# A change to a kernel

A Trainium2 kernel in Tile for eight cores. Each change is traced through the code before it is run; then its result is given, and at the end why.

## The inputs

From the reference program:

~~~python
kernel_name = 'mk_flamingo_gated_d1_seqx_r4_3d3011'
~~~

The reference program's inputs, by name, type and shape, before any split over the cores:

~~~text
x: bfloat16 [4, 512, 512]
ctx_1024: bfloat16 [4, 512, 256]
g_xattn: bfloat16 [1]
g_ffn: bfloat16 [1]
L0_xattn_in_proj_w: bfloat16 [512, 256]
L0_xattn_conv_w: bfloat16 [512, 4]
L0_xattn_conv_b: bfloat16 [512]
L0_xattn_x_proj_w: bfloat16 [48, 512]
L0_xattn_dt_proj_w: bfloat16 [512, 16]
L0_xattn_dt_proj_b: bfloat16 [512]
L0_xattn_A_log: bfloat16 [512, 16]
L0_xattn_D: bfloat16 [512]
L0_ffn_Wr: bfloat16 [32, 512]
L0_ffn_U: bfloat16 [32, 512, 16]
L0_ffn_V: bfloat16 [32, 16, 512]
L0_ffn_attr: bfloat16 [32, 32]
L0_ffn_Wa: bfloat16 [1, 32]
~~~

## The kernel

This version passes the check below. Lines that stand in the diff are not repeated here, as marked.

~~~python
import functools
from concourse import bass, mybir
from concourse.libnrt import (
    TRN2_NUM_CORES_PER_NODE,
    PhysicalAddress,
    get_dma_mask_from_physical,
    logical_to_physical_core_id,
)
from concourse.masks import make_identity
from concourse.kernels.custom_comms.operand import DstId, remote_transfer
F32 = mybir.dt.float32
BF = mybir.dt.bfloat16
ALU = mybir.AluOpType
AF = mybir.ActivationFunctionType
NODE = TRN2_NUM_CORES_PER_NODE
# ... lines 16 to 27 stand in the diff
        if mask >> e & 1 and m < k:
            out |= 1 << e
            m += 1
    assert m == k, (mask, k)
    return out
@functools.cache
def _plan(node_id_4):
    phys_of = [logical_to_physical_core_id(lg, node_id_4, trn_type="TRN2") for lg in range(NODE)]
    progs = {}
    for lg, ps in enumerate(phys_of):
        base = lg - lg % 8
        rank = lg % 8
        me, mate, root = ps, phys_of[base + (rank ^ 1)], phys_of[base]
        m_mate = get_dma_mask_from_physical(ps, mate)
        e_mate = _engines(m_mate, 8)
        e_self = _engines(get_dma_mask_from_physical(ps, ps) & ~e_mate, 8)
        e_root = _engines(get_dma_mask_from_physical(ps, root), 8)
# ... lines 45 to 382 stand in the diff
~~~

## The check

Each version is built for the chip and then run in the instruction-level simulator with its race detector on. The run must end, and the outputs must be finite and agree with the reference within bounds. A version can fail by a data race, a semaphore race, a deadlock, NaN or inf, wrong values, a read of memory that it has not written, or a refusal by the build. The simulator fills memory that was never written with NaN and refuses most reads of bytes that still belong to an earlier tile. Tile gives a tile its slot at its first write; tiles of one tag take their slots in the order in which the code first writes them, while other ready work may be reordered; a deadlock over slots is found when the kernel is built.

## Change 1, to the kernel above

~~~diff
--- before.py
+++ after.py
@@ -16,12 +16,19 @@
 L = 512
 CH = 256
 NCH = L // CH
+TB = CH // 2
+LB = CH // 128
 N = 16
-BLK = 128
-NPOOL = 26
 def input_shard_spec():
     b = ("core_a", "core_b")
-    return {"x": (b, None, None), "ctx_1024": (b, None, None)}
+    return {
+        "x": (b, None, None),
+        "ctx_1024": (b, None, None),
+        "L0_xattn_dt_proj_w": ("hbm", None),
+        "L0_xattn_dt_proj_b": ("hbm",),
+        "L0_xattn_A_log": ("hbm", None),
+        "L0_xattn_D": ("hbm",),
+    }
 def _engines(mask, k):
     out, m = 0, 0
     for e in range(16):
@@ -45,338 +52,535 @@
         progs[ps] = (rank, (me, e_self), (mate, e_mate), (root, e_root))
     return tuple(progs[ph] for ph in range(NODE))
 def kernel(tc, ins, outs):
+    engines = {mybir.EngineType.PE, mybir.EngineType.Activation, mybir.EngineType.DVE,
+               mybir.EngineType.Pool, mybir.EngineType.SP}
+    with (
+        tc.sbuf_pool(name="const", bufs=1) as cp,
+        tc.sbuf_pool(name="work", bufs=6) as wp,
+        tc.sbuf_pool(name="small", bufs=2) as sp,
+        tc.psum_pool(name="psA", bufs=2) as psA,
+        tc.psum_pool(name="psB", bufs=3) as psB,
+        tc.psum_pool(name="psY", bufs=1) as psY,
+        tc.manual_schedule(engines=engines),
+    ):
+        _emit(tc, ins, outs[0], cp, wp, sp, psA, psB, psY)
+def _emit(tc, ins, out, cp, wp, sp, psA, psB, psY):
     nc = tc.nc
-    out = outs[0]
     V, S, G, T, SY = nc.vector, nc.scalar, nc.gpsimd, nc.tensor, nc.sync
     x, ctx = ins["x"], ins["ctx_1024"]
     P = "L0_xattn_"
     n_arms = NODE if _plan(0) == _plan(1) else 4 * NODE
-    with (
-        tc.sbuf_pool(name="const", bufs=1) as cp,
-        tc.sbuf_pool(name="work", bufs=3) as wp,
-        tc.sbuf_pool(name="small", bufs=2) as sp,
-        tc.psum_pool(name="psA", bufs=2) as psA,
-        tc.psum_pool(name="psB", bufs=3) as psB,
-        tc.psum_pool(name="psY", bufs=1) as psY,
-    ):
-        pid = nc.partition_id()
-        half = pid % 2
-        own = half * 256
-        oth = (1 - half) * 256
-        def cst(shape, dt, name):
-            return cp.tile(shape, dt, name=name)
-        ctx_s = cst([128, 4, 256], BF, "ctx_s")
-        w_s = cst([128, 4, 256], BF, "w_s")
-        xp_s = cst([48, 512], BF, "xp_s")
-        cw_s = cst([128, 4, 4], BF, "cw_s")
-        cb_s = cst([128, 4], BF, "cb_s")
-        dtw_s = cst([128, 2, 48], BF, "dtw_s")
-        dtb_s = cst([128, 2], BF, "dtb_s")
-        al_s = cst([128, 2, 16], BF, "al_s")
-        D_s = cst([128, 2], BF, "D_s")
-        gx_s = cst([128, 2], BF, "gx_s")
-        xz_s = cst([128, 2, 512], BF, "xz_s")
-        xr_s = cst([128, NCH, 512], BF, "xr_s")
-        U_s = cst([128, 4, 512], BF, "U_s")
-        V_s = cst([128, 4, 512], BF, "V_s")
-        wr_s = cst([32, 512], BF, "wr_s")
-        at_s = cst([32, 32], BF, "at_s")
-        wa_s = cst([32, 1], BF, "wa_s")
-        W = ins[P + "in_proj_w"]
-        SY.dma_start(out=ctx_s[:], in_=ctx[0].rearrange("(t p) d -> p t d", p=128))
-        S.dma_start(out=w_s[:, 0:2, :], in_=W[bass.ds(own, 256), :].rearrange("(t p) d -> p t d", p=128))
-        S.dma_start(out=w_s[:, 2:4, :], in_=W[bass.ds(oth, 256), :].rearrange("(t p) d -> p t d", p=128))
-        xpw = ins[P + "x_proj_w"]
-        for k, (d0, s0) in enumerate(((0, 32), (16, 16), (32, 0))):
-            SY.dma_start(out=xp_s[d0:d0 + 16, 0:256], in_=xpw[s0:s0 + 16, bass.ds(own, 256)])
-            SY.dma_start(out=xp_s[d0:d0 + 16, 256:512], in_=xpw[s0:s0 + 16, bass.ds(oth, 256)])
-        def vec(dst, src, o, eng):
-            eng.dma_start(out=dst, in_=src[bass.ds(o, 256)].rearrange("(t p) -> p t", p=128))
-        cw = ins[P + "conv_w"]
-        S.dma_start(out=cw_s[:, 0:2, :], in_=cw[bass.ds(own, 256), :].rearrange("(t p) k -> p t k", p=128))
-        S.dma_start(out=cw_s[:, 2:4, :], in_=cw[bass.ds(oth, 256), :].rearrange("(t p) k -> p t k", p=128))
-        vec(cb_s[:, 0:2], ins[P + "conv_b"], own, S)
-        vec(cb_s[:, 2:4], ins[P + "conv_b"], oth, S)
-        V.memset(dtw_s[:], 0.0)
-        SY.dma_start(out=dtw_s[:, :, 32:48], in_=ins[P + "dt_proj_w"][bass.ds(own, 256), :].rearrange("(t p) k -> p t k", p=128))
-        vec(dtb_s[:], ins[P + "dt_proj_b"], own, SY)
-        SY.dma_start(out=al_s[:], in_=ins[P + "A_log"][bass.ds(own, 256), :].rearrange("(t p) k -> p t k", p=128))
-        vec(D_s[:], ins[P + "D"], own, SY)
-        G.dma_start(out=gx_s[:, 0:1], in_=ins["g_xattn"][:].unsqueeze(0).broadcast_to([128, 1]))
-        G.dma_start(out=gx_s[:, 1:2], in_=ins["g_ffn"][:].unsqueeze(0).broadcast_to([128, 1]))
-        SY.dma_start(out=xz_s[:], in_=x[0, bass.ds(own, 256), :].rearrange("(t p) l -> p t l", p=128))
-        for c in range(NCH):
-            SY.dma_start(out=xr_s[:, c, :], in_=x[0, bass.ds(half * 128 + c * CH, 128), :])
-        G.dma_start(out=wr_s[:], in_=ins["L0_ffn_Wr"][:, :])
-        G.dma_start(out=at_s[:], in_=ins["L0_ffn_attr"][:, :])
-        G.dma_start(out=wa_s[:], in_=ins["L0_ffn_Wa"][:, :].rearrange("o a -> a o"))
-        Uv = ins["L0_ffn_U"][:, :, :].rearrange("s (t p) r -> p t s r", p=128)
+    U32 = mybir.dt.uint32
+    def cst(shape, dt, name):
+        return cp.tile(shape, dt, name=name)
+    def pa(shape, dt=F32):
+        return psA.tile(shape, dt, name="pa")
+    def pbt(shape, dt=F32):
+        return psB.tile(shape, dt, name="pb")
+    ctx_s = cst([128, 4, 256], BF, "ctx_s")
+    w_s = cst([128, 4, 256], BF, "w_s")
+    xp_s = cst([48, 512], BF, "xp_s")
+    cw_s = cst([128, 4, 4], BF, "cw_s")
+    cb_s = cst([128, 4], BF, "cb_s")
+    dtw_s = cst([128, 2, 16], BF, "dtw_s")
+    dtb_s = cst([128, 2], BF, "dtb_s")
+    al_s = cst([128, 2, 16], BF, "al_s")
+    D_s = cst([128, 2], BF, "D_s")
+    gx_s = cst([128, 2], BF, "gx_s")
+    xz_s = cst([128, 2, 512], BF, "xz_s")
+    xr_s = cst([128, NCH, 512], BF, "xr_s")
+    U_s = cst([128, 4, 512], BF, "U_s")
+    V_s = cst([128, 4, 512], BF, "V_s")
+    wr_s = cst([32, 512], BF, "wr_s")
+    at_s = cst([32, 32], BF, "at_s")
+    wa_s = cst([32, 1], BF, "wa_s")
+    scr = nc.dram_tensor("c_rows", [N, L], BF)
+    S.dma_start(out=w_s[:], in_=ins[P + "in_proj_w"][:, :].rearrange("(t p) d -> p t d", p=128))
+    SY.dma_start(out=ctx_s[:], in_=ctx[0].rearrange("(t p) d -> p t d", p=128))
+    S.dma_start(out=cw_s[:], in_=ins[P + "conv_w"][:, :].rearrange("(t p) k -> p t k", p=128))
+    SY.dma_start(out=xp_s[:], in_=ins[P + "x_proj_w"][:, :])
+    SY.dma_start(out=dtw_s[:], in_=ins[P + "dt_proj_w"][:, :].rearrange("(t p) k -> p t k", p=128))
+    SY.dma_start(out=cb_s[:], in_=ins[P + "conv_b"][:].rearrange("(t p) -> p t", p=128))
+    hs = SY.partition_id() % 2
+    for t in range(2):
+        SY.dma_start(out=xz_s[:, t, :], in_=x[0, bass.ds(hs * 256 + t * 128, 128), :])
+    SY.dma_start(out=dtb_s[:], in_=ins[P + "dt_proj_b"][:].rearrange("(t p) -> p t", p=128))
+    SY.dma_start(out=al_s[:], in_=ins[P + "A_log"][:, :].rearrange("(t p) k -> p t k", p=128))
+    SY.dma_start(out=D_s[:], in_=ins[P + "D"][:].rearrange("(t p) -> p t", p=128))
+    ident = cst([128, 128], BF, "ident")
+    make_identity(nc, ident[:])
+    G.dma_start(out=gx_s[:, 0:1], in_=ins["g_xattn"][:].unsqueeze(0).broadcast_to([128, 1]))
+    G.dma_start(out=gx_s[:, 1:2], in_=ins["g_ffn"][:].unsqueeze(0).broadcast_to([128, 1]))
+    warm = cst([128, 512], BF, "warm")
+    V.memset(warm[:].bitcast(U32), 0)
+    S.preload_act_table_set("silu_and_others")
+    pw = pbt([128, 512])
+    for i in range(8):
+        T.matmul(pw[:], warm[:, 0:128], warm[:], start=True, stop=True)
+    idS = cst([128, 64], BF, "idS")
+    G.tensor_tensor(idS[:], ident[:, 0:64], ident[:, 64:128], ALU.add)
+    idN = cst([128, 64, N], BF, "idN")
+    G.tensor_copy(idN[:], idS[:].unsqueeze(2).broadcast_to([128, 64, N]))
+    mhalf = cst([128, 2], F32, "mhalf")
+    V.memset(mhalf[:], -0.5)
+    eps = cst([128, 1], F32, "eps")
+    V.memset(eps[:], 1e-5)
+    ncmean = cst([128, 128], BF, "ncmean")
+    V.memset(ncmean[:], -1.0 / 512)
+    msk = cst([128, 2], F32, "msk")
+    V.memset(msk[:], 0.0)
+    V.memset(msk[0:64, 0:1], 1.0)
+    V.memset(msk[64:128, 1:2], 1.0)
+    xin = cst([128, 4, 3 + L], BF, "xin")
+    V.memset(xin[:, :, 0:3], 0.0)
+    hv = V.partition_id() % 2
+    hg = G.partition_id() % 2
+    Gt = cst([128, 8, NCH, 512], BF, "Gt")
+    G.memset(Gt[:].rearrange("p a b c -> p (a b c)").bitcast(U32), 0)
+    ctxT = cst([128, 2, 512], BF, "ctxT")
+    wT = cst([128, 2, 512], BF, "wT")
+    xpT = cst([128, 4, 48], BF, "xpT")
+    dtT = cst([16, 2, 128], BF, "dtT")
+    W2T = cst([128, 4, 256], BF, "W2T")
+    cwf = cst([128, 4, 4], F32, "cwf")
+    cbf = cst([128, 4], F32, "cbf")
+    cdg = cst([128, 4, 4, 128], BF, "cdg")
+    dtbf = cst([128, 2], F32, "dtbf")
+    Df = cst([128, 2], F32, "Df")
+    tg = cst([128, 2], F32, "tg")
+    u = cst([128, 4, L], BF, "u")
+    uo = cst([128, 2, L], BF, "uo")
+    sz = cst([128, 2, L], BF, "sz")
+    xd = cst([N, L], BF, "xd")
+    BT = cst([128, 4, N], BF, "BT")
+    dgB = cst([128, 4, 64, N], BF, "dgB")
+    nA = cst([128, 2, N], F32, "nA")
+    delta = cst([128, 2, L], F32, "delta")
+    du = cst([128, 2, L], BF, "du")
+    duT = cst([128, 2, 2, 4, 128], BF, "duT")
+    Cb = cst([128, N, L], BF, "Cb")
+    mn = cst([128, 2, L], F32, "mn")
+    Ddg = cst([128, 2, 128], BF, "Ddg")
+    hh = cst([128, 2, N, L], BF, "hh")
+    p = pa([128, 2, 512], BF)
+    for t in range(4):
+        for d in range(2):
+            T.transpose(p[:, d, t * 128:(t + 1) * 128], w_s[:, t, d * 128:(d + 1) * 128], ident[:])
+    pc = pa([128, 2, 512], BF)
+    for t in range(4):
+        for d in range(2):
+            T.transpose(pc[:, d, t * 128:(t + 1) * 128], ctx_s[:, t, d * 128:(d + 1) * 128], ident[:])
+    V.tensor_copy(wT[:, :, 0:256], p[:, :, 0:256])
+    S.copy(ctxT[:, 0, :], pc[:, 0, :])
+    V.tensor_copy(ctxT[:, 1, :], pc[:, 1, :])
+    S.copy(wT[:, :, 256:512], p[:, :, 256:512])
+    V.tensor_copy(cwf[:], cw_s[:])
+    def mk_cdg(e):
+        for k in range(4):
+            V.tensor_scalar(cdg[:, e, k, :], ident[:], cwf[:, e, k:k + 1], 1.0, ALU.mult, ALU.mult)
+    def in_proj(e):
+        q = pbt([128, 512])
+        for d in range(2):
+            T.matmul(q[:], wT[:, d, e * 128:(e + 1) * 128], ctxT[:, d, :], start=d == 0, stop=d == 1)
+        if e == 0:
+            S.copy(xin[:, e, 3:], q[:])
+        else:
+            V.tensor_copy(xin[:, e, 3:], q[:])
+    def conv(e):
+        q = pbt([128, 512])
+        for k in range(4):
+            T.matmul(q[:], cdg[:, e, k, :], xin[:, e, k:k + L], start=k == 0, stop=k == 3)
+        S.activation(u[:, e, :], q[:], AF.Silu, bias=cbf[:, e:e + 1])
+    mk_cdg(0)
+    in_proj(0)
+    in_proj(1)
+    G.tensor_copy(cbf[:], cb_s[:])
+    q = pa([128, 4, 48], BF)
+    for e in range(4):
+        T.transpose(q[:, e, :], xp_s[:, e * 128:(e + 1) * 128], ident[0:48, 0:48])
+    S.copy(xpT[:], q[:])
+    q = pa([16, 2, 128], BF)
+    for e in range(2):
+        T.transpose(q[:, e, :], dtw_s[:, e, :], ident[:])
+    S.copy(dtT[:], q[:])
+    mk_cdg(1)
+    conv(0)
+    in_proj(2)
+    G.tensor_copy(dtbf[:], dtb_s[:])
+    G.tensor_copy(Df[:], D_s[:])
+    st6 = cst([128, 2, 6], F32, "st6")
+    mvz = cst([128, 2, 2], F32, "mvz")
+    rz = cst([128, 2], F32, "rz")
+    nmz = cst([128, 2], F32, "nmz")
+    mk_cdg(2)
+    conv(1)
+    in_proj(3)
+    mk_cdg(3)
+    conv(2)
+    for k in range(2):
+        q = pa([128, 2, 256])
+        for j in range(2):
+            T.matmul(q[:, j, :], xp_s[0:16, (2 * k + j) * 128:(2 * k + j + 1) * 128],
+                     dtT[:].rearrange("p a b -> p (a b)"), start=True, stop=True)
+        if k:
+            V.tensor_copy(W2T[:, 2:4], q[:])
+        else:
+            S.copy(W2T[:, 0:2], q[:])
+    for t in range(2):
+        V.bn_stats(st6[:, t, :], xz_s[:, t, :])
+        V.bn_aggr(mvz[:, t, :], st6[:, t, :])
+    V.tensor_scalar(rz[:], mvz[:, :, 1], 1e-5, None, ALU.add)
+    G.tensor_tensor(rz[:], rz[:], mhalf[:], ALU.pow)
+    V.scalar_tensor_tensor(nmz[:], mvz[:, :, 0], -1.0, rz[:], ALU.mult, ALU.mult)
+    S.activation(tg[:], gx_s[:], AF.Tanh)
+    for t in range(2):
+        S.activation(sz[:, t, :], xz_s[:, t, :], AF.Silu, bias=nmz[:, t:t + 1], scale=rz[:, t:t + 1])
+    conv(3)
+    S.preload_act_table_set("natural_log_exp_and_others")
+    S.activation(nA[:], al_s[:], AF.Exp)
+    G.tensor_scalar(nA[:], nA[:], -1.0, 1.0, ALU.mult, ALU.mult)
+    pd = [pa([128, L]), pa([128, L])]
+    H = [slice(0, 256), slice(256, 512)]
+    def dt_mm(e):
+        for k in range(3):
+            T.matmul(pd[e][:], W2T[:, k, e * 128:(e + 1) * 128], u[:, k, :], start=k == 0, stop=False, skip_group_check=True)
+        for c in range(2):
+            T.matmul(pd[e][:, H[c]], W2T[:, 3, e * 128:(e + 1) * 128], u[:, 3, H[c]], start=False, stop=True, skip_group_check=True)
+    def sp_min(e, sl, eng=V):
+        eng.tensor_scalar(mn[:, e, sl], pd[e][:, sl], dtbf[:, e:e + 1], 60.0, ALU.add, ALU.min)
+    def sp_act(e, sl):
+        S.activation(mn[:, e, sl], mn[:, e, sl], AF.Exp)
+        S.activation(mn[:, e, sl], mn[:, e, sl], AF.Ln, bias=1.0)
+    def sp_max(e, sl):
+        V.scalar_tensor_tensor(delta[:, e, sl], pd[e][:, sl], dtbf[:, e:e + 1], mn[:, e, sl], ALU.add, ALU.max)
+    def mk_du(e, sl):
+        V.tensor_tensor(du[:, e:e + 1, sl], delta[:, e:e + 1, sl], u[:, bass.ds(hv * 2 + e, 1), sl], ALU.mult)
+    def mk_duT(e, c):
+        q = pa([128, 2, 128], BF)
+        for i in range(2):
+            lb = c * 2 + i
+            T.transpose(q[:, i, :], du[:, e, lb * 128:(lb + 1) * 128], ident[:])
+        V.tensor_scalar(duT[:, e, 0, 2 * c:2 * c + 2], q[:], msk[:, 0:1], None, ALU.mult)
+        S.activation(duT[:, e, 1, 2 * c:2 * c + 2], q[:], AF.Copy, scale=msk[:, 1:2])
+    def mk_dgB(c, n0, n1):
+        for lb in range(2 * c, 2 * c + 2):
+            V.tensor_tensor(dgB[:, lb, :, n0:n1], idN[:, :, n0:n1],
+                            BT[:, lb, n0:n1].unsqueeze(1).broadcast_to([128, 64, n1 - n0]), ALU.mult)
+    def c_pe(n, c):
+        q = pbt([128, 2, 256])
+        for j in range(2):
+            T.matmul(q[:, j, :], ident[0:16, n + j:n + j + 1].broadcast_to([16, 128]), xd[:, H[c]], start=True, stop=True)
+        S.copy(Cb[:, n:n + 2, H[c]], q[:])
+    dt_mm(0)
+    q = pbt([128, 4, N])
+    for lb in range(4):
+        for e in range(4):
+            T.matmul(q[:, lb, :], u[:, e, lb * 128:(lb + 1) * 128], xpT[:, e, 16:32], start=e == 0, stop=e == 3)
+    px16 = pbt([N, L])
+    for e in range(4):
+        T.matmul(px16[:], xpT[:, e, 32:48], u[:, e, :], start=e == 0, stop=e == 3)
+    dt_mm(1)
+    sp_min(0, H[0])
+    sp_act(0, H[0])
+    sp_min(0, H[1])
+    V.tensor_copy(BT[:], q[:])
+    sp_max(0, H[0])
+    mk_du(0, H[0])
+    sp_act(0, H[1])
+    mk_dgB(0, 0, 4)
+    S.copy(xd[:], px16[:])
+    SY.dma_start(out=scr[:, :], in_=xd[:])
+    for n in range(4, N, 4):
+        SY.dma_start(out=Cb[:, n:n + 4, :], in_=scr[n:n + 4, :].unsqueeze(0).broadcast_to([128, 4, L]))
+    G.tensor_copy(uo[:], u[:, bass.ds(hg * 2, 2), :])
+    for e in range(2):
+        G.tensor_scalar(Ddg[:, e, :], ident[:], Df[:, e:e + 1], 1.0, ALU.mult, ALU.mult)
+    for c in range(NCH):
+        SY.dma_start(out=xr_s[:, c, :], in_=x[0, bass.ds(hs * TB + c * CH, TB), :])
+    SY.dma_start(out=wr_s[:], in_=ins["L0_ffn_Wr"][:, :])
+    SY.dma_start(out=at_s[:], in_=ins["L0_ffn_attr"][:, :])
+    SY.dma_start(out=wa_s[:], in_=ins["L0_ffn_Wa"][:, :].rearrange("o a -> a o"))
+    Uv = ins["L0_ffn_U"][:, :, :].rearrange("s (t p) r -> p t s r", p=128)
+    for t in range(4):
+        SY.dma_start(out=U_s[:, t, :].rearrange("p (s r) -> p s r", r=16), in_=Uv[:, t])
+    SY.dma_start(out=V_s[:], in_=ins["L0_ffn_V"][:, :, :].rearrange("s r h -> (s r) h").rearrange("(t p) h -> p t h", p=128))
+    units = [(0, 0, 0), (0, 2, 0), (0, 0, 1), (0, 2, 1)]
+    units += [(0, n, None) for n in range(4, N)]
+    units += [(1, n, 0) for n in range(0, N, 2)]
+    units += [(1, n, 1) for n in range(0, N, 2)]
+    NU = len(units)
+    pbs, dAs, hcs = {}, {}, {}
+    def b_mm(i):
+        e, n, c = units[i]
+        pbs[i] = q = pbt([128, 512])
+        if c is None:
+            for lb in range(4):
+                for h in range(2):
+                    T.matmul(q[:, lb * 128 + h * 64:lb * 128 + h * 64 + 64], duT[:, e, h, lb, :], dgB[:, lb, :, n],
+                             start=True, stop=True)
+        else:
+            qv = q[:].rearrange("p (j l) -> p j l", j=2)
+            for k in range(2):
+                for h in range(2):
+                    T.matmul(qv[:, :, k * 128 + h * 64:k * 128 + h * 64 + 64], duT[:, e, h, 2 * c + k, :],
+                             dgB[:, 2 * c + k, :, n:n + 2].rearrange("p l n -> p n l"), start=True, stop=True)
+    def exps(i):
+        e, n, c = units[i]
+        dAs[i] = d = wp.tile([128, 512], F32, name="dA")
+        if c is None:
+            S.activation(d[:], delta[:, e, :], AF.Exp, scale=nA[:, e, n:n + 1])
+        else:
+            for j in range(2):
+                S.activation(d[:, j * 256:(j + 1) * 256], delta[:, e, H[c]], AF.Exp, scale=nA[:, e, n + j:n + j + 1])
+    def scan(i):
+        e, n, c = units[i]
+        q, d = pbs.pop(i), dAs.pop(i)
+        if c is None:
+            V.tensor_tensor_scan(hh[:, e, n, :], d[:], q[:], 0.0, ALU.mult, ALU.add)
+        else:
+            for j in range(2):
+                init = hh[:, e, n + j, 255:256] if c else 0.0
+                V.tensor_tensor_scan(hh[:, e, n + j, H[c]], d[:, H[j]], q[:, H[j]], init, ALU.mult, ALU.add)
+    def hcm(i):
+        e, n, c = units[i]
+        hcs[i] = t = wp.tile([128, 512], BF, name="hc")
+        if c is None:
+            G.tensor_tensor(t[:], hh[:, e, n, :], Cb[:, n, :], ALU.mult)
+        else:
+            G.tensor_tensor(t[:].rearrange("p (j l) -> p j l", j=2), hh[:, e, n:n + 2, H[c]], Cb[:, n:n + 2, H[c]], ALU.mult)
+    pys = {}
+    left = {}
+    for e, n, c in units:
+        for k in ([0, 1] if c is None else [c]):
+            left[(e, k)] = left.get((e, k), 0) + (1 if c is None else 2)
+    def y_begin(e, c):
+        if e == 0:
+            if c == 0:
+                t = psY.tile([128, L], F32, name="py", bufs=2)
+                T.matmul(t[:], Ddg[:, e, :], uo[:, e, :], start=True, stop=False, skip_group_check=True)
+                pys[(0, 0)], pys[(0, 1)] = t[:, H[0]], t[:, H[1]]
+                pys["full"] = t
+        else:
+            t = psY.tile([128, 256], F32, name="py", bufs=2)
+            T.matmul(t[:], Ddg[:, e, :], uo[:, e, H[c]], start=True, stop=False, skip_group_check=True)
+            pys[(e, c)] = t[:]
+    def y_mm(i):
+        e, n, c = units[i]
+        t = hcs.pop(i)
+        for k in ([0, 1] if c is None else [c]):
+            if (e, k) not in pys:
+                y_begin(e, k)
+        if c is None:
+            for k in range(2):
+                left[(e, k)] -= 1
+            T.matmul(pys["full"][:], ident[:], t[:], start=False, stop=left[(e, 1)] == 0, skip_group_check=True)
+        else:
+            for j in range(2):
+                left[(e, c)] -= 1
+                T.matmul(pys[(e, c)], ident[:], t[:, H[j]], start=False, stop=left[(e, c)] == 0, skip_group_check=True)
+    y2 = cst([128, NCH, 2, 2, TB], BF, "y2")
+    yr = cst([128, NCH, 4, TB], BF, "yr")
+    o_s = cst([128, NCH, 512], BF, "o_s")
+    def y_end(e, c):
+        V.scalar_tensor_tensor(
+            y2[:, c, :, e, :], pys[(e, c)].rearrange("p (b l) -> p b l", b=2), tg[:, 0:1],
+            sz[:, e, H[c]].rearrange("p (b l) -> p b l", b=2), ALU.mult, ALU.mult)
+    WrT = cst([128, 4, 32], BF, "WrT")
+    Wrc = cst([128, 4, 32], BF, "Wrc")
+    Uc = cst([128, 4, 512], BF, "Uc")
+    awb = cst([128, 32], F32, "awb")
+    xrT = cst([128, NCH, 4, TB], BF, "xrT")
+    def set_wr():
+        q = pa([128, 4, 32], BF)
         for t in range(4):
-            G.dma_start(out=U_s[:, t, :].rearrange("p (s r) -> p s r", r=16), in_=Uv[:, t])
-        G.dma_start(out=V_s[:], in_=ins["L0_ffn_V"][:, :, :].rearrange("s r h -> (s r) h").rearrange("(t p) h -> p t h", p=128))
-        ident = cst([128, 128], BF, "ident")
-        make_identity(nc, ident[:])
-        idN = cst([128, BLK, N], BF, "idN")
-        V.tensor_copy(idN[:], ident[:].unsqueeze(2).broadcast_to([128, BLK, N]))
-        Ex = cst([32, 32, 16], BF, "Ex")
-        V.tensor_copy(Ex[:], ident[0:32, 0:32].unsqueeze(2).broadcast_to([32, 32, 16]))
-        mhalf = cst([128, 2], F32, "mhalf")
-        V.memset(mhalf[:], -0.5)
-        Gt = cst([128, 8, NCH, 512], BF, "Gt")
-        G.memset(Gt[:].rearrange("p a b c -> p (a b c)").bitcast(mybir.dt.uint32), 0)
-        S.preload_act_table_set("silu_and_others")
-        tg = cst([128, 2], F32, "tg")
-        S.activation(tg[:], gx_s[:], AF.Tanh)
-        st6 = sp.tile([128, 2, 6], F32, name="st6")
-        mvz = cst([128, 2, 2], F32, "mvz")
-        rz = cst([128, 2], F32, "rz")
-        nmz = cst([128, 2], F32, "nmz")
-        for t in range(2):
-            V.bn_stats(st6[:, t, :], xz_s[:, t, :])
-            V.bn_aggr(mvz[:, t, :], st6[:, t, :])
-        V.tensor_scalar(rz[:], mvz[:, :, 1], 1e-5, None, ALU.add)
-        G.tensor_tensor(rz[:], rz[:], mhalf[:], ALU.pow)
-        V.scalar_tensor_tensor(nmz[:], mvz[:, :, 0], -1.0, rz[:], ALU.mult, ALU.mult)
-        sz = cst([128, 2, 512], BF, "sz")
-        for t in range(2):
-            S.activation(sz[:, t, :], xz_s[:, t, :], AF.Silu, bias=nmz[:, t:t + 1], scale=rz[:, t:t + 1])
-        cwf = cst([128, 4, 4], F32, "cwf")
-        V.tensor_copy(cwf[:], cw_s[:])
-        cbf = cst([128, 4], F32, "cbf")
-        V.tensor_copy(cbf[:], cb_s[:])
-        dtbf = cst([128, 2], F32, "dtbf")
-        V.tensor_copy(dtbf[:], dtb_s[:])
-        Df = cst([128, 2], F32, "Df")
-        V.tensor_copy(Df[:], D_s[:])
-        ctxT = cst([128, 2, 512], BF, "ctxT")
-        wT = cst([128, 2, 512], BF, "wT")
-        for dst, src in ((ctxT, ctx_s), (wT, w_s)):
-            p = psA.tile([128, 2, 512], BF, name="pa")
-            for d in range(2):
-                for t in range(4):
-                    T.transpose(p[:, d, t * 128:(t + 1) * 128], src[:, t, d * 128:(d + 1) * 128], ident[:])
-            V.tensor_copy(dst[:, 0, :], p[:, 0, :])
-            S.copy(dst[:, 1, :], p[:, 1, :])
-        cdg = cst([128, 4, 4, 128], BF, "cdg")
-        for e in range(4):
+            T.transpose(q[:, t, :], wr_s[:, t * 128:(t + 1) * 128], ident[0:32, 0:32])
+        S.copy(WrT[:], q[:])
+    def set_wrc():
+        q = pa([128, 4, 32])
+        for t in range(4):
+            T.matmul(q[:, t, :], ident[:], WrT[:, t, :], start=True, stop=False)
             for k in range(4):
-                V.tensor_scalar(cdg[:, e, k, :], ident[:], cwf[:, e, k:k + 1], None, ALU.mult)
-        Ddg = cst([128, 2, 128], BF, "Ddg")
-        for e in range(2):
-            V.tensor_scalar(Ddg[:, e, :], ident[:], Df[:, e:e + 1], None, ALU.mult)
-        xin = cst([128, 4, 3 + L], BF, "xin")
-        V.memset(xin[:, :, 0:3], 0.0)
-        for e in range(4):
-            p = psB.tile([128, 512], F32, name="pb")
-            for d in range(2):
-                T.matmul(p[:], wT[:, d, e * 128:(e + 1) * 128], ctxT[:, d, :], start=d == 0, stop=d == 1)
-            if e % 2:
-                V.tensor_copy(xin[:, e, 3:], p[:])
-            else:
-                S.copy(xin[:, e, 3:], p[:])
-        u = cst([128, 4, L], BF, "u")
-        for e in range(4):
-            p = psB.tile([128, 512], F32, name="pb")
-            for k in range(4):
-                T.matmul(p[:], cdg[:, e, k, :], xin[:, e, k:k + L], start=k == 0, stop=k == 3)
-            S.activation(u[:, e, :], p[:], AF.Silu, bias=cbf[:, e:e + 1])
-        S.preload_act_table_set("natural_log_exp_and_others")
-        xpT = cst([128, 4, 48], BF, "xpT")
-        p = psA.tile([128, 4, 48], BF, name="pa")
-        for e in range(4):
-            T.transpose(p[:, e, :], xp_s[:, e * 128:(e + 1) * 128], ident[0:48, 0:48])
-        V.tensor_copy(xpT[:], p[:])
-        dtT = cst([48, 2, 128], BF, "dtT")
-        p = psA.tile([48, 2, 128], BF, name="pa")
-        for e in range(2):
-            T.transpose(p[:, e, :], dtw_s[:, e, :], ident[:])
-        V.tensor_copy(dtT[:], p[:])
-        xd = cst([48, L], BF, "xd")
-        p = psB.tile([48, 512], F32, name="pb")
-        for e in range(4):
-            T.matmul(p[:], xpT[:, e, :], u[:, e, :], start=e == 0, stop=e == 3)
-        V.tensor_copy(xd[:], p[:])
-        BT = cst([128, 4, N], BF, "BT")
-        p = psA.tile([128, 4, N], F32, name="pa")
-        for lb in range(4):
-            for e in range(4):
-                T.matmul(p[:, lb, :], u[:, e, lb * 128:(lb + 1) * 128], xpT[:, e, 16:32], start=e == 0, stop=e == 3)
-        V.tensor_copy(BT[:], p[:])
-        dgB = cst([128, 4, BLK, N], BF, "dgB")
-        for lb in range(4):
-            V.tensor_tensor(dgB[:, lb], idN[:], BT[:, lb, :].unsqueeze(1).broadcast_to([128, BLK, N]), ALU.mult)
-        nA = cst([128, 2, N], F32, "nA")
-        S.activation(nA[:], al_s[:], AF.Exp)
-        V.tensor_scalar(nA[:], nA[:], -1.0, None, ALU.mult)
-        delta = cst([128, 2, L], F32, "delta")
-        du = cst([128, 2, L], BF, "du")
-        for e in range(2):
-            p = psB.tile([128, 512], F32, name="pb")
-            T.matmul(p[:], dtT[:, e, :], xd[:], start=True, stop=True)
-            mn = wp.tile([128, L], F32, name="mn")
-            V.tensor_scalar(mn[:], p[:], dtbf[:, e:e + 1], 60.0, ALU.add, ALU.min)
-            S.activation(mn[:], mn[:], AF.Exp)
-            S.activation(mn[:], mn[:], AF.Ln, bias=1.0)
-            V.scalar_tensor_tensor(delta[:, e, :], p[:], dtbf[:, e:e + 1], mn[:], ALU.add, ALU.max)
-            V.tensor_tensor(du[:, e, :], delta[:, e, :], u[:, e, :], ALU.mult)
-        duT = cst([128, 4, 2, 128], BF, "duT")
-        p = psA.tile([128, 4, 2, 128], BF, name="pa")
-        for lb in range(4):
-            for e in range(2):
-                T.transpose(p[:, lb, e, :], du[:, e, lb * 128:(lb + 1) * 128], ident[:])
-        V.tensor_copy(duT[:], p[:])
-        Cb = cst([128, NCH, N, CH], BF, "Cb")
-        def c_bcast(c):
-            for n in range(0, N, 2):
-                p = psB.tile([128, 2, CH], F32, name="pb")
-                for j in range(2):
-                    T.matmul(p[:, j, :], ident[0:48, n + j:n + j + 1].broadcast_to([48, 128]), xd[:, c * CH:(c + 1) * CH], start=True, stop=True)
-                S.copy(Cb[:, c, n:n + 2, :], p[:])
-        WrT = cst([128, 4, 32], BF, "WrT")
-        awb = cst([128, 32], F32, "awb")
-        def ffn_setup():
-            p = psA.tile([128, 4, 32], BF, name="pa")
+                T.matmul(q[:, t, :], ncmean[:], WrT[:, k, :], start=False, stop=k == 3)
+        S.copy(Wrc[:], q[:])
+    def set_u(t, hf):
+        q = pa([128, 256])
+        T.matmul(q[:], ident[:], U_s[:, t, H[hf]], start=True, stop=False)
+        for k in range(4):
+            T.matmul(q[:], ncmean[:], U_s[:, k, H[hf]], start=False, stop=k == 3)
+        S.copy(Uc[:, t, H[hf]], q[:])
+    atT = cst([32, 32], BF, "atT")
+    def set_at():
+        q = pa([32, 32], BF)
+        T.transpose(q[:], at_s[:], ident[0:32, 0:32])
+        S.copy(atT[:], q[:])
+    def set_aw():
+        q = pa([128, 32])
+        T.matmul(q[:], wa_s[:].broadcast_to([32, 128]), atT[:], start=True, stop=True)
+        S.activation(awb[:], q[:], AF.Exp, scale=-1.0)
+        V.tensor_scalar(awb[:], awb[:], 1.0, None, ALU.add)
+        V.reciprocal(awb[:], awb[:])
+    def set_xrT(c):
+        q = pa([128, 4, TB], BF)
+        for t in range(4):
+            T.transpose(q[:, t, :], xr_s[:, c, t * 128:(t + 1) * 128], ident[:])
+        S.copy(xrT[:, c], q[:])
+    def ffn(c):
+        st = {}
+        def s0():
+            st["px"] = px = psY.tile([128, 512], F32, name="px")
+            T.matmul(px[:], ident[:], xr_s[:, c, :], start=True, stop=False, skip_group_check=True)
+        def s1():
+            px = st["px"]
             for t in range(4):
-                T.transpose(p[:, t, :], wr_s[:, t * 128:(t + 1) * 128], ident[0:32, 0:32])
-            V.tensor_copy(WrT[:], p[:])
-            atT = cst([32, 32], BF, "atT")
-            p = psA.tile([32, 32], BF, name="pa")
-            T.transpose(p[:], at_s[:], ident[0:32, 0:32])
-            V.tensor_copy(atT[:], p[:])
-            p = psA.tile([128, 32], F32, name="pa")
-            T.matmul(p[:], wa_s[:].broadcast_to([32, 128]), atT[:], start=True, stop=True)
-            S.activation(awb[:], p[:], AF.Exp, scale=-1.0)
-            V.tensor_scalar(awb[:], awb[:], 1.0, None, ALU.add)
-            V.reciprocal(awb[:], awb[:])
-        hl = cst([128, 2, N, NCH], BF, "hl")
-        y2 = cst([128, NCH, 2, 2, 128], BF, "y2")
-        yr = cst([128, NCH, 4, 128], BF, "yr")
-        o_s = cst([128, NCH, 512], BF, "o_s")
-        def scan_chunk(c):
-            l0 = c * CH
-            for e in range(2):
-                py = psY.tile([128, CH], F32, name="py", bufs=2)
-                T.matmul(py[:], Ddg[:, e, :], u[:, e, l0:l0 + CH], start=True, stop=False)
-                for n in range(0, N, 2):
-                    pb = psB.tile([128, 2, CH], F32, name="pb")
-                    for i in range(CH // BLK):
-                        lb, r0 = (l0 + i * BLK) // 128, (i * BLK) % 128
-                        T.matmul(
-                            pb[:, :, i * BLK:(i + 1) * BLK],
-                            duT[r0:r0 + BLK, lb, e, :],
-                            dgB[r0:r0 + BLK, lb, :, n:n + 2].rearrange("p l n -> p n l"),
-                            start=True, stop=True,
-                        )
-                    dA = wp.tile([128, 2, CH], F32, name="dA")
-                    h = wp.tile([128, 2, CH], BF, name="h")
-                    for j in range(2):
-                        S.activation(dA[:, j, :], delta[:, e, l0:l0 + CH], AF.Exp, scale=nA[:, e, n + j:n + j + 1])
-                        init = 0.0 if c == 0 else hl[:, e, n + j, c - 1:c]
-                        V.tensor_tensor_scan(h[:, j, :], dA[:, j, :], pb[:, j, :], init, ALU.mult, ALU.add)
-                    if c + 1 < NCH:
-                        G.tensor_copy(hl[:, e, n:n + 2, c], h[:, :, CH - 1])
-                    hc = wp.tile([128, 2, CH], BF, name="hc")
-                    eng = G if (e * N + n) % 32 < NPOOL else V
-                    eng.tensor_tensor(hc[:], h[:], Cb[:, c, n:n + 2, :], ALU.mult)
-                    for j in range(2):
-                        T.matmul(py[:], ident[:], hc[:, j, :], start=False, stop=n + j == N - 1)
-                V.scalar_tensor_tensor(
-                    y2[:, c, :, e, :], py[:].rearrange("p (b l) -> p b l", b=2), tg[:, 0:1],
-                    sz[:, e, l0:l0 + CH].rearrange("p (b l) -> p b l", b=2), ALU.mult, ALU.mult)
-        def ffn_chunk(c):
-            px = psY.tile([128, 512], F32, name="px")
-            T.matmul(px[:], ident[:], xr_s[:, c, :], start=True, stop=False)
+                T.matmul(px[:, t * 128:(t + 1) * 128], yr[:, c, t, :], ident[:], start=False, stop=t == 3, skip_group_check=True)
+            st["x1T"] = x1T = sp.tile([128, 4, TB], BF, name="x1T")
+            V.tensor_tensor(x1T[:], yr[:, c], xrT[:, c], ALU.add)
+            st["ps"] = ps = pa([128, 32])
             for t in range(4):
-                T.matmul(px[:, t * 128:(t + 1) * 128], yr[:, c, t, :], ident[:], start=False, stop=t == 3)
+                T.matmul(ps[:], x1T[:, t, :], Wrc[:, t, :], start=t == 0, stop=t == 3)
+        def s2():
+            st["ph"] = ph = pa([128, 512])
+            for t in range(4):
+                T.matmul(ph[:], st["x1T"][:, t, :], Uc[:, t, :], start=t == 0, stop=t == 3)
             s6 = sp.tile([128, 6], F32, name="s6")
             mv = sp.tile([128, 2], F32, name="mv")
-            r = sp.tile([128, 1], F32, name="r")
-            V.bn_stats(s6[:], px[:])
+            V.bn_stats(s6[:], st["px"][:])
             V.bn_aggr(mv[:], s6[:])
-            V.tensor_scalar(r[:], mv[:, 1:2], 1e-5, None, ALU.add)
-            G.tensor_tensor(r[:], r[:], mhalf[:, 0:1], ALU.pow)
-            xn = sp.tile([128, 512], BF, name="xn")
-            V.tensor_scalar(xn[:], px[:], mv[:, 0:1], r[:], ALU.subtract, ALU.mult)
-            pt = psA.tile([128, 4, 128], BF, name="pa")
-            for t in range(4):
-                T.transpose(pt[:, t, :], xn[:, t * 128:(t + 1) * 128], ident[:])
-            xnT = sp.tile([128, 4, 128], BF, name="xnT")
-            S.copy(xnT[:], pt[:])
-            ps = psA.tile([128, 32], F32, name="pa")
-            for t in range(4):
-                T.matmul(ps[:], xnT[:, t, :], WrT[:, t, :], start=t == 0, stop=t == 3)
-            ph = psA.tile([128, 4, 128], F32, name="pa")
-            for m in range(4):
-                for t in range(4):
-                    T.matmul(ph[:, m, :], U_s[:, t, m * 128:(m + 1) * 128], xnT[:, t, :], start=t == 0, stop=t == 3)
-            m8 = sp.tile([128, 8], F32, name="m8")
-            V.max(m8[:], ps[:])
-            nmx = sp.tile([128, 1], F32, name="nmx")
-            V.tensor_scalar(nmx[:], m8[:, 0:1], -1.0, None, ALU.mult)
-            ex = sp.tile([128, 32], F32, name="ex")
-            Z = sp.tile([128, 1], F32, name="Z")
-            S.activation(ex[:], ps[:], AF.Exp, bias=nmx[:], accum_out=Z[:])
+            st["r"] = r = sp.tile([128, 1], F32, name="r")
+            lv = sp.tile([128, 1], F32, name="lv")
+            S.activation(lv[:], mv[:, 1:2], AF.Ln, bias=eps[:])
+            S.activation(r[:], lv[:], AF.Exp, scale=-0.5)
+            st["m8"] = m8 = sp.tile([128, 8], F32, name="m8")
+            V.max(m8[:], st["ps"][:])
+            sd = sp.tile([128, 32], F32, name="sd")
+            V.tensor_scalar(sd[:], st["ps"][:], m8[:, 0:1], None, ALU.subtract)
+            st["ex"] = ex = sp.tile([128, 32], F32, name="ex")
+            st["Z"] = Z = sp.tile([128, 1], F32, name="Z")
+            S.activation(ex[:], sd[:], AF.Exp, scale=r[:], accum_out=Z[:])
+            st["x1"] = x1 = sp.tile([128, 512], F32, name="x1")
+            S.copy(x1[:], st["px"][:])
+        def s3():
             em = sp.tile([128, 32], F32, name="em")
             sm = sp.tile([128, 1], F32, name="sm")
-            V.scalar_tensor_tensor(em[:], ps[:], m8[:, 1:2], ex[:], ALU.is_ge, ALU.mult, accum_out=sm[:])
+            V.scalar_tensor_tensor(em[:], st["ps"][:], st["m8"][:, 1:2], st["ex"][:], ALU.is_ge, ALU.mult, accum_out=sm[:])
+            w = sp.tile([128, 512], BF, name="w")
+            V.tensor_tensor(w[:].rearrange("p (s r) -> p s r", r=16), st["ph"][:].rearrange("p (s r) -> p s r", r=16),
+                            em[:].unsqueeze(2).broadcast_to([128, 32, 16]), ALU.mult)
+            st["em"], st["sm"], st["w"] = em, sm, w
+        def s4():
+            q = pa([128, 4, 128], BF)
+            for m in range(4):
+                T.transpose(q[:, m, :], st["w"][:, m * 128:(m + 1) * 128], ident[:])
+            wv = sp.tile([128, 4, 128], BF, name="wv")
+            V.tensor_copy(wv[:, 0:2], q[:, 0:2])
+            S.copy(wv[:, 2:4], q[:, 2:4])
+            st["pv"] = pv = pa([128, 512])
+            for m in range(4):
+                T.matmul(pv[:], wv[:, m, :], V_s[:, m, :], start=m == 0, stop=m == 3)
             den = sp.tile([128, 1], F32, name="den")
-            V.scalar_tensor_tensor(den[:], Z[:], 1e-8, sm[:], ALU.mult, ALU.add)
+            V.scalar_tensor_tensor(den[:], st["Z"][:], 1e-8, st["sm"][:], ALU.mult, ALU.add)
             rd = sp.tile([128, 1], F32, name="rd")
             V.reciprocal(rd[:], den[:])
             jk = sp.tile([128, 32], F32, name="jk")
-            ga = sp.tile([128, 1], F32, name="ga")
-            V.scalar_tensor_tensor(jk[:], em[:], rd[:], awb[:], ALU.mult, ALU.mult, accum_out=ga[:])
+            st["ga"] = ga = sp.tile([128, 1], F32, name="ga")
+            V.scalar_tensor_tensor(jk[:], st["em"][:], rd[:], awb[:], ALU.mult, ALU.mult, accum_out=ga[:])
             V.tensor_scalar(ga[:], ga[:], 0.2, 0.9, ALU.mult, ALU.add)
             V.tensor_scalar(ga[:], ga[:], rd[:], tg[:, 1:2], ALU.mult, ALU.mult)
-            gp = sp.tile([128, 32], BF, name="gp")
-            V.tensor_scalar(gp[:], em[:], ga[:], None, ALU.mult)
-            pgt = psA.tile([32, 128], BF, name="pa")
-            T.transpose(pgt[:], gp[:], ident[:])
-            gT = sp.tile([32, 128], BF, name="gT")
-            V.tensor_copy(gT[:], pgt[:])
-            pg = psA.tile([128, 4, 128], F32, name="pa")
-            for m in range(4):
-                T.matmul(pg[:, m, :], Ex[:, m * 8:(m + 1) * 8, :].rearrange("p s r -> p (s r)"), gT[:], start=True, stop=True)
-            ge = sp.tile([128, 4, 128], BF, name="ge")
-            S.copy(ge[:], pg[:])
-            wv = sp.tile([128, 4, 128], BF, name="wv")
-            V.tensor_tensor(wv[:], ph[:], ge[:], ALU.mult)
-            for m in range(4):
-                T.matmul(px[:], wv[:, m, :], V_s[:, m, :], start=False, stop=m == 3, skip_group_check=True)
-            S.copy(o_s[:, c, :], px[:])
-        with tc.collective(replica_groups=[list(range(8))], shared_outs=[yr[:], Gt[:]], sems=2 * NCH) as cc:
-            def exchange(c):
-                for arm in tc.SwitchCoreId([mybir.EngineType.Pool], n=n_arms):
-                    rank, me, mate, root = _plan(arm.node_id_4 & 1)[arm.pa.phys]
-                    h = rank % 2
-                    ts = []
-                    for (dst, eng), blk in ((me, h), (mate, 1 - h)):
-                        pa = PhysicalAddress.from_phys(dst)
-                        ts.append(remote_transfer(
-                            dst_ids=[DstId(rid=pa.rid, pnc=pa.pnc)], dma_engine_mask=eng,
-                            remote_sem=cc.sems[c].sem,
-                            src=y2[:, c, blk, :, :], dst=yr[:, c, 2 * h:2 * h + 2, :]))
-                    cc.remote_dma_fused(ts)
-                cc.wait_inc(cc.sems[c], 16, acquire=[yr[:, c]])
-            def gather(c):
-                for arm in tc.SwitchCoreId([mybir.EngineType.Pool], n=n_arms):
-                    rank, me, mate, root = _plan(arm.node_id_4 & 1)[arm.pa.phys]
-                    pa = PhysicalAddress.from_phys(root[0])
-                    cc.remote_dma_fused([remote_transfer(
-                        dst_ids=[DstId(rid=pa.rid, pnc=pa.pnc)], dma_engine_mask=root[1],
-                        remote_sem=cc.sems[NCH + c].sem,
-                        src=o_s[:, c, :], dst=Gt[:, rank, c, :])])
-                    if rank == 0:
-                        cc.wait_inc(cc.sems[NCH + c], 64, acquire=[Gt[:, :, c]])
-                for r in range(8):
-                    b, h = r // 2, r % 2
-                    eng = SY if r % 2 else S
-                    eng.dma_start(out=out[b, c * CH + h * 128:c * CH + h * 128 + 128, :], in_=Gt[:, r, c, :])
-            for c in range(NCH):
-                c_bcast(c)
-                scan_chunk(c)
-                if c == 0:
-                    ffn_setup()
-                exchange(c)
-                ffn_chunk(c)
-                gather(c)
+            V.tensor_scalar(ga[:], ga[:], st["r"][:], None, ALU.mult)
+        def s5():
+            V.scalar_tensor_tensor(o_s[:, c, :], st["pv"][:], st["ga"][:], st["x1"][:], ALU.mult, ALU.add)
+        return [s0, s1, s2, s3, s4, s5]
+    with tc.collective(replica_groups=[list(range(8))], shared_outs=[yr[:], Gt[:]], sems=2 * NCH) as cc:
+        def send(c):
+            for arm in tc.SwitchCoreId([mybir.EngineType.Pool], n=n_arms):
+                rank, me, mate, root = _plan(arm.node_id_4 & 1)[arm.pa.phys]
+                h = rank % 2
+                ts = []
+                for (dst, eng), blk in ((me, h), (mate, 1 - h)):
+                    pad = PhysicalAddress.from_phys(dst)
+                    ts.append(remote_transfer(
+                        dst_ids=[DstId(rid=pad.rid, pnc=pad.pnc)], dma_engine_mask=eng,
+                        remote_sem=cc.sems[c].sem,
+                        src=y2[:, c, blk, :, :], dst=yr[:, c, 2 * h:2 * h + 2, :]))
+                cc.remote_dma_fused(ts)
+        def recv(c):
+            cc.wait_inc(cc.sems[c], 16, acquire=[yr[:, c]])
+        def gather(c):
+            for arm in tc.SwitchCoreId([mybir.EngineType.Pool], n=n_arms):
+                rank, me, mate, root = _plan(arm.node_id_4 & 1)[arm.pa.phys]
+                pad = PhysicalAddress.from_phys(root[0])
+                cc.remote_dma_fused([remote_transfer(
+                    dst_ids=[DstId(rid=pad.rid, pnc=pad.pnc)], dma_engine_mask=root[1],
+                    remote_sem=cc.sems[NCH + c].sem,
+                    src=o_s[:, c, :], dst=Gt[:, rank, c, :])])
+                if rank == 0:
+                    cc.wait_inc(cc.sems[NCH + c], 64, acquire=[Gt[:, :, c]])
+            for h in range(2):
+                SY.dma_start(
+                    out=out[:, c * CH + h * TB:c * CH + (h + 1) * TB, :].rearrange("b p f -> p b f"),
+                    in_=Gt[:, h::2, c, :])
+        f0, f1 = ffn(0), ffn(1)
+        side = {}
+        def at(i, fn, *a):
+            side.setdefault(i, []).append((fn, a))
+        at(1, sp_max, 0, H[1])
+        at(1, mk_du, 0, H[1])
+        at(1, mk_duT, 0, 1)
+        at(1, mk_dgB, 1, 0, 4)
+        at(2, mk_dgB, 0, 4, 16)
+        at(3, mk_dgB, 1, 4, 16)
+        at(5, sp_min, 1, slice(0, 512))
+        at(5, sp_act, 1, slice(0, 512))
+        at(7, sp_max, 1, slice(0, 512))
+        at(8, mk_du, 1, slice(0, 512))
+        at(9, mk_duT, 1, 0)
+        at(10, mk_duT, 1, 1)
+        at(11, set_wr)
+        at(11, set_at)
+        at(12, set_wrc)
+        at(12, set_aw)
+        at(13, set_xrT, 0)
+        at(14, set_xrT, 1)
+        for k in range(8):
+            at(15 + k, set_u, k // 2, k % 2)
+        at(18, y_end, 0, 0)
+        at(18, y_end, 0, 1)
+        at(26, y_end, 1, 0)
+        at(26, send, 0)
+        at(26, f0[0])
+        at(28, recv, 0)
+        at(28, f0[1])
+        at(29, f0[2])
+        at(30, f0[3])
+        at(31, f0[4])
+        mk_duT(0, 0)
+        b_mm(0)
+        exps(0)
+        c_pe(0, 0)
+        exps(1)
+        b_mm(1)
+        c_pe(2, 0)
+        for i in range(NU):
+            for fn, a in side.get(i, ()):
+                fn(*a)
+            if i == 1:
+                c_pe(0, 1)
+            if i == 2:
+                c_pe(2, 1)
+            if i + 2 < NU:
+                b_mm(i + 2)
+                exps(i + 2)
+            scan(i)
+            hcm(i)
+            if i >= 2:
+                y_mm(i - 2)
+        y_mm(NU - 2)
+        y_mm(NU - 1)
+        y_end(1, 1)
+        send(1)
+        f0[5]()
+        recv(1)
+        gather(0)
+        for f in f1:
+            f()
+        gather(1)
~~~

### Trace

1. The diff, hunk by hunk.
- Constants and shards: TB=128 and LB=2 come in, BLK and NPOOL go. dt_proj, A_log and D become sharded over "hbm".
- Pools: psA has 2 slots, psB 3, psY 1 by default ("py" asks for 2), work 6, small 2. `tc.manual_schedule(engines=engines)` names all five engines.
- Loads: weights in natural order, own halves through the shard or `hs`, plus a DRAM scratch `scr` for the C rows.
- Setup: warm-up matmuls, `idS`, `msk`, `W2T`, and two long-lived tiles `pd` under tag "pa".
- Scan: 32 units with helpers placed by `at(i, ...)`, results in `hh`.
- FFN: centred weights `Wrc` and `Uc`, split into s0 to s5.
- Exchange: send and recv separated; semaphores remain 2 per kind.

2. PSUM total: "pa" 2, "pb" 3, "py" 2 and "px" 1 make 8 banks, and the largest tile is 2 KiB ([128,2,512] BF or [128,512] F32). It fits exactly, so no spare bank is left for a third slot under "pa".

3. Shard indices. `x` has batch over core_a and core_b, and `out[:, ...]` takes `Gt[:, h::2, c, :]`, so rank r holds batch r // 2, which leaves the low bit for "hbm". The own rows are `hs * 256`, and `u` is now in natural order, with own blocks `hv * 2 + e` and `hg * 2`. dt_proj_w arrives as 256 own rows, which matches `dtw_s[128, 2, 16]`. These agree.

4. W2T. `xp_s[0:16, ...]` holds the dt rows as loaded, K=16, with `dtT` [16, 256]. The output [128 d, 256 own] sums over four k in `dt_mm`. `xpT[:, e, 16:32]` is B and `32:48` is C in the natural layout. In `dt_mm` the first matmul has `start=True` over the full 512 columns, and the last k is split into halves with `start=False`; the PSUM bits stay set, so both halves add. Values close.

5. B product. `duT[:, e, 0]` is masked to partitions 0-63 and `[..., 1]` to 64-127; `idS` has a one at column l mod 64. The h=0 matmul yields columns 0-63 and the h=1 matmul columns 64-127. Correct for each 128 block.

6. Slots of "pb". The last ones before the loop: BT's q, px16, b_mm(0), c_pe(0,0), b_mm(1), c_pe(2,0). At i=0, b_mm(2) takes the slot freed by the `S.copy` in c_pe(2,0), while b0 and b1 stay live; scan(0) follows. At i=1 c_pe(0,1) takes b0's slot, and b_mm(3) takes it after that copy. At a middle trip, i=10, b10, b11 and b12 are live: three. No wait here depends on something later in code.

7. Slots of "py". The full tile for e=0 starts at i=2 with y_mm(0). y_mm(15) falls at i=17, and y_end(0,0) and y_end(0,1) at i=18 precede y_mm(16). y_mm(23) falls at i=25, y_end(1,0) at 26, and y_mm(24) at 26 opens the third tile in the slot already freed at 18. The counts in `left` reach 0: e=0 has 4+12=16 per half, e=1 has 16 per half. Closed.

8. Slots of "pa", setup. The w and ctx transposes, xpT, dtT and the two W2T tiles each have readers emitted before a third tile is opened. Then `pd = [pa([128, L]), pa([128, L])]` gets its slots in `dt_mm(0)` and `dt_mm(1)`, both emitted before the units.

9. Last readers of `pd`. For pd[0], emitted early: `sp_min(0, H[0])`, `sp_min(0, H[1])`, `sp_max(0, H[0])`. The fourth reader is `at(1, sp_max, 0, H[1])`, run at i=1. For pd[1], the readers are `at(5, sp_min, 1, ...)` and `at(7, sp_max, 1, ...)`. So until i=1 both "pa" slots are held.

10. Is another "pa" tile written before i=1? The code after the side table begins with `mk_duT(0, 0)`, ahead of the loop. It does `q = pa([128, 2, 128], BF)` and `T.transpose(q[:, i, :], ...)`: a third "pa" tile. Its first write needs pd[0] or pd[1] released. The nearest release is pd[0]'s, after `sp_max(0, H[1])` on Vector.

11. Can Vector reach that sp_max? In code order Vector has `V.tensor_scalar(duT[:, e, 0, 2 * c:2 * c + 2], q[:], ...)` from mk_duT(0,0) first, then scan(0), then sp_max(0,H[1]). The tensor_scalar reads q, which the transposes have not written. So the transpose waits for sp_max, sp_max stands behind tensor_scalar, and tensor_scalar waits for the transpose. ScalarE's `S.activation(duT[:, e, 1, ...])` waits for q too, and b_mm(0) and scan(0) wait for duT. The cycle closes, if Vector keeps code order.

12. Does it keep code order? `tc.manual_schedule(engines=engines)` lists DVE and PE among all five, which by its name takes the written order. If the scheduler were free, sp_max(0,H[1]) depends only on `sp_act(0, H[1])` and could be hoisted, and the cycle would vanish. The printed code defines no more of that call; the careful interleaving by `at` shows the order is intended to be literal. The Trainium skill describes VectorE's queue as strict FIFO, so once queued, sp_max cannot overtake.

13. Among the remaining "pa" uses: mk_duT(0,1) at i=1 comes after sp_max, so it would find pd[0]'s slot. The set_* tiles at 11-22 come after pd[1]'s release. In the FFN, ps and ph are live through s3, then q and pv; `f0[5]()` frees pv before f1 opens two. Those close.

14. Exchange: send(0) at 26 follows y_end(1,0); recv(0) at 28 precedes f0[1], which reads `yr`. `cc.sems[c]` gets one exchange each, waited once with 16; the gather keeps 64 on its own semaphores. `Gt` is cleared early, as before. The root output DMA covers batches through `Gt[:, h::2, c, :]`, four ranks per h. Closed.

15. Other reads: the `scr` rows 4-15 are written in full before the broadcast reads in the same SP order, and the data dependency needs a completion wait; the dram tensor's tracking is not printed. `Cb` rows 0-3 come from c_pe. `hh[:, e, n + j, 255:256]` is written by the c=0 unit of the same e and n. The largest parts of SBUF use are hh 32 KiB, Cb 16, Gt 16 and work 18; the total is within the limit.

16. Weighing: one fault stands, three live tiles under a tag of two slots, with the release emitted behind the consumer of the third. In the written order it holds on every run and is met when the build resolves the slots, before any value or race. The only doubt is whether the manual schedule lets Vector move sp_max forward. The forecast is a deadlock at `mk_duT(0, 0)`.

Verdict before the run: it deadlocks (chance of passing: 20 in 100).

### Result

The version deadlocked.

~~~text
concourse.bass_interp.DeadlockException: Deadlock detected!
Tile pa_402 (needed by I-403, InstMatmult from kernel.py::262) is waiting for a slot of tag 'pa' (without tag= or offset=, a tile's tag is its name) of pool 'psA' (bufs=2); all of that tag's slots are held by pa_327, pa_328.
If the tiles on a line above must be live at the same time, raise bufs= for their tag or give some of them another tag.
Core 0, ins I-404, InstMatmult from kernel.py::262 deadlocked waiting for instruction I-403, InstMatmult from kernel.py::262 to start in instruction I-404
Core 0, ins I-405, InstTensorScalarPtr from kernel.py::263 deadlocked waiting for instruction I-403, InstMatmult from kernel.py::262 to complete in instruction I-405
Core 0, ins I-405, InstTensorScalarPtr from kernel.py::263 deadlocked waiting for instruction I-404, InstMatmult from kernel.py::262 to complete in instruction I-405
Core 0, ins I-406, InstActivation from kernel.py::264 deadlocked waiting for instruction I-403, InstMatmult from kernel.py::262 to complete in instruction I-406
Core 0, ins I-406, InstActivation from kernel.py::264 deadlocked waiting for instruction I-405, InstTensorScalarPtr from kernel.py::263 to complete in instruction I-406
Core 0, ins I-406, InstActivation from kernel.py::264 deadlocked waiting for instruction I-404, InstMatmult from kernel.py::262 to complete in instruction I-406
Core 0, ins I-408, InstMatmult from kernel.py::325 deadlocked waiting for instruction I-405, InstTensorScalarPtr from kernel.py::263 to complete in instruction I-408
Core 0, ins I-408, InstMatmult from kernel.py::325 deadlocked waiting for instruction I-404, InstMatmult from kernel.py::262 to start in instruction I-408
Core 0, ins I-409, InstMatmult from kernel.py::325 deadlocked waiting for instruction I-406, InstActivation from kernel.py::264 to complete in instruction I-409
Core 0, ins I-409, InstMatmult from kernel.py::325 deadlocked waiting for instruction I-40
~~~

## Trying a fix

Steps 10 and 11 found this: `pa_402` is the tile of `mk_duT(0, 0)`, I-403 its transpose, `pa_327` and `pa_328` the `pd` pair; the message is cut. `sp_max(0, H[1])` must precede it. Likewise, `b_mm(2)`, `exps(2)` and `b_mm(4)` precede their helpers' writes; those move earlier.

~~~diff
--- before.py
+++ after.py
@@ -524,10 +524,9 @@
         def at(i, fn, *a):
             side.setdefault(i, []).append((fn, a))
-        at(1, sp_max, 0, H[1])
-        at(1, mk_du, 0, H[1])
-        at(1, mk_duT, 0, 1)
-        at(1, mk_dgB, 1, 0, 4)
+        at(0, mk_du, 0, H[1])
+        at(0, mk_duT, 0, 1)
+        at(0, mk_dgB, 1, 0, 4)
         at(2, mk_dgB, 0, 4, 16)
-        at(3, mk_dgB, 1, 4, 16)
+        at(2, mk_dgB, 1, 4, 16)
         at(5, sp_min, 1, slice(0, 512))
         at(5, sp_act, 1, slice(0, 512))
@@ -554,4 +553,5 @@
         at(30, f0[3])
         at(31, f0[4])
+        sp_max(0, H[1])
         mk_duT(0, 0)
         b_mm(0)
~~~

`pd[0]` is now released before `mk_duT(0, 0)`, and that slot then serves `mk_duT(0, 1)` while `pd[1]` keeps the other. Trip 0 issues unit 2 and trip 2 issues unit 4, so `duT`, `delta` and all four blocks of `dgB` are now written before those reads. No tile is added. The remaining risk is a fault that the deadlock hid, chiefly the ordering through `scr` or the exchange. Chance of passing: 77 in 100.

The patched version passed the check.

The run confirms that the patched order builds and gives values within bounds; it was not run on a chip. The patch cures the slot cycle. Its moves of the `at` helpers were not tested alone, so the early reads rest on the code. In the patched order `sp_max(0, H[1])`, which needs `sp_act(0, H[1])`, and the second half's helpers of trip 0 now precede `scan(0)` on Vector.

## Why change 1 failed

A "pa" tile's first write waits until one of the two holders has had its last reader; `bufs=2` and the message give that rule. Under the manual schedule, that reader must not stand behind a wait for the new tile. Before the change, delta's product took a "pb" tile, and its readers stood in the same pass of the loop over `e`, ahead of the "pa" tile for `duT`.

By the code, a second fault lay behind this one. A trip runs its `side` helpers, then `b_mm(i + 2)` and `exps(i + 2)`, so the data that these two read for unit k must be written by the helpers of trip k - 2 at the latest. Unit 2 is `(0, 0, 1)`: trip 0 would read the second half of `delta`, `duT` and `dgB`, which trip 1 writes. Unit 4 is `(0, 4, None)`: trip 2 would read `dgB` blocks that trip 3 writes. The deadlock came first, so no run showed these reads of unwritten bytes.

On a chip. The build stops while the instructions are being ordered, so no program exists and nothing reaches a chip.

The trace in hindsight. The forecast was right, for the right cause. Steps 8 to 11 decided it: the two `pd` tiles, their last readers, the third "pa" tile, and Vector's order. Step 12's doubt, whether `sp_max` could be moved forward, is settled by the deadlock: it was not moved. Its claim that `sp_max(0, H[1])` depends only on `sp_act(0, H[1])` does not hold: `exps(2)` in trip 0 reads the same half of `delta` earlier in code, so that write also waits for that read.

Step 16's "one fault stands" does not hold. The trace checked slots trip by trip, but not whether each helper writes before the look-ahead of two units reads; the patched version moves those helpers too. Step 6's account of "pb" holds.

To carry over. When long-lived tiles share a tag with short helpers under a manual schedule, list each tile's last reader. When all slots of the tag are held, check that for at least one holder no remaining reader waits, by its engine's order or through data, for an instruction that needs the new tile. Where a loop issues work some units ahead, check each helper's trip against the trip that issues its reader.
